# Pairing the scalar engine's weight splits, output parks and token splits over two LoRA units per trip, with the matching vector-engine order

A Trainium2 kernel in raw Bass, reviewed for correctness before it was run.

## The reference

~~~python
import numpy as np
import jax
import jax.numpy as jnp
def _softmax(x, axis=-1):
    return jax.nn.softmax(x, axis=axis)
def _gelu(x):
    return jax.nn.gelu(x, approximate=True)
def _silu(x):
    return jax.nn.silu(x)
def _sigmoid(x):
    return jax.nn.sigmoid(x)
def _layernorm(x, axis=-1, eps=1e-05):
    m = jnp.mean(x, axis=axis, keepdims=True)
    v = jnp.var(x, axis=axis, keepdims=True)
    return (x - m) / jnp.sqrt(v + eps)
def _scatter_add(tgt, idx, src, axis=0):
    return tgt.at[idx].add(src)
def _segment_sum(src, seg, n):
    return jax.ops.segment_sum(src, seg, n)
kernel_name = 'mk_adaln_ffn_d1_seqx_r4_86e2f0'
def setup_inputs(seed: int=0):
    np.random.seed(seed)
    _w = jnp.asarray
    def _rec_inputs():
        import jax
        import jax.numpy as jnp
        _rk = jax.random.key(seed)
        x = -7.109e-05 + 0.9999 * jax.random.normal(jax.random.fold_in(_rk, 1), (8, 256, 1024), jnp.float32)
        _lenS = 256 - jax.random.randint(jax.random.fold_in(_rk, 7), (8,), 0, max(1, 256 // 4) + 1, jnp.int32)
        _lenS2 = 256 - jax.random.randint(jax.random.fold_in(_rk, 8), (8,), 0, max(1, 256 // 4) + 1, jnp.int32)
        itok_B_0_15 = jax.random.randint(jax.random.fold_in(_rk, 11), (8,), 0, 16, jnp.int32)
        return (x, itok_B_0_15)
    x, itok_B_0_15 = _rec_inputs()
    def _L0_cond_setup():
        import jax, jax.numpy as jnp
        import numpy as np
        MAX_LORAS = 16
        IN, OUT = (1024, 1024)
        B, S = (8, 512)
        key = jax.random.key(seed)
        k1, k2, k3 = jax.random.split(key, 3)
        x = jax.random.normal(k1, (B, S, IN), dtype=jnp.float32)
        adapter_ids = jax.random.randint(k2, (B,), 0, MAX_LORAS)
        weight = jax.random.normal(k3, (MAX_LORAS, OUT, IN), dtype=jnp.float32) * 0.02
        return {'x': x, 'adapter_ids': adapter_ids, 'weight': weight}
    _L0_cond_all = _L0_cond_setup()
    _L0_cond_in = {k: v for k, v in _L0_cond_all.items() if k in ('weight',)}
    del _L0_cond_all
    def _L0_ffn_setup():
        import jax, jax.numpy as jnp
        import numpy as np
        B, L, H, Dh, M = (4, 512, 16, 64, 256)
        D = H * Dh
        key = jax.random.key(seed)
        kx, ku, kd, kp = jax.random.split(key, 4)
        x = jax.random.normal(kx, (B, L, D), dtype=jnp.float32)
        up = jax.random.normal(ku, (H, Dh, M), dtype=jnp.float32)
        down = jax.random.normal(kd, (H, M, Dh), dtype=jnp.float32)
        perm = jax.random.permutation(kp, D)
        return {'x': x, 'up': up, 'down': down, 'perm': perm}
    _L0_ffn_all = _L0_ffn_setup()
    _L0_ffn_in = {k: v for k, v in _L0_ffn_all.items() if k in ('up', 'down', 'perm')}
    del _L0_ffn_all
    return {'x': x, 'itok_B_0_15': itok_B_0_15, 'L0_cond_weight': _L0_cond_in['weight'], 'L0_ffn_up': _L0_ffn_in['up'], 'L0_ffn_down': _L0_ffn_in['down'], 'L0_ffn_perm': _L0_ffn_in['perm']}
def reference(x, itok_B_0_15, L0_cond_weight, L0_ffn_up, L0_ffn_down, L0_ffn_perm):
    import jax
    import jax.numpy as jnp
    def _L0_cond_ref(x, adapter_ids, weight):
        import jax, jax.numpy as jnp
        import numpy as np
        MAX_LORAS = 16
        IN, OUT = (1024, 1024)
        B, S = (8, 512)
        w = weight[adapter_ids]
        return jnp.einsum('bsi,boi->bso', x, w)
    def _L0_ffn_ref(x, up, down, perm):
        import jax, jax.numpy as jnp
        import numpy as np
        B, L, H, Dh, M = (4, 512, 16, 64, 256)
        D = H * Dh
        b, l, Dm = x.shape
        h, d = (up.shape[0], up.shape[1])
        unperm = jnp.argsort(perm)
        t = x.reshape(b * l, Dm)
        t = t[:, perm]
        t = t.reshape(b * l, h, d)
        t = jnp.einsum('bhd,hdm->bhm', t, up)
        t = jax.nn.gelu(t, approximate=False)
        t = jnp.einsum('bhm,hmd->bhd', t, down)
        t = t.reshape(b * l, h * d)
        t = t[:, unperm]
        out = t.reshape(b, l, Dm)
        return out
    x = x + _L0_ffn_ref(_L0_cond_ref(x, itok_B_0_15, L0_cond_weight), L0_ffn_up, L0_ffn_down, L0_ffn_perm)
    return x
_drawn_inputs = setup_inputs
def setup_inputs(seed=0):
    import zlib
    import numpy as np
    out = dict(_drawn_inputs(seed))
    spreads = {}
    factors = {}
    for name, (base, spread) in spreads.items():
        noise = np.random.default_rng([zlib.crc32(name.encode()), seed]).standard_normal(out[name].shape)
        drawn = base * np.exp(spread * noise) if base else spread * noise
        out[name] = jnp.asarray(drawn.astype(out[name].dtype))
    for name, factor in factors.items():
        out[name] = (out[name] * factor).astype(out[name].dtype)
    return out
~~~

## The kernel before

This version passed the check below.

~~~python
from contextlib import ExitStack
import numpy as np
import concourse.bass as bass
from concourse import mybir
F32 = mybir.dt.float32
F32R = mybir.dt.float32r
I32 = mybir.dt.int32
ALU = mybir.AluOpType
ACT = mybir.ActivationFunctionType
P = 128
B, S, D = 8, 256, 1024
NW = 16
H, DH, M = 16, 64, 256
KT = D // P
OU = 256
OT = OU // P
LPB = D // OU
BC = 2
CH = B // BC
TOK = BC * S
LU = BC * LPB
FU = H // 2
MT = M // P
HALF = KT // 2
NL = B * LPB
NF = CH * FU
FIRST = [(0, 1), (1, 3), (3, 5), (5, KT)]
PIECES = len(FIRST)
X_BY_ACT = 3
X_AHEAD = 3
HALF_PIECE = 2
APART = 1
WARM = 11
WRAW, WS, XS = 4, 2, 2
YS, TG, SS, HS, XR = 4, 16, 8, 8, 10
PAIR, BANKS = 2, 4
GROUP = 8
GROUPS = NF // GROUP
PARTS = GROUP * MT
COPIED = (2, 5, 8, 11)
GELU_PLACE = {0: 0, 1: 1, 3: 2, 4: 3, 6: 4, 7: 5, 9: 6, 10: 7, 12: 8, 2: 9, 13: 10, 5: 11, 14: 12, 15: 13, 8: 14, 11: 15}
UP_UNITS = (16, 17)
UP_HEADS = FU // len(UP_UNITS)
UP_AFTER, DOWN_AFTER = 12, 15
UP_AT = 8
T_FROM = 16
LATE = NF // 2
def build(nc, x_cols, x_rows, x_late, w, up, down, perm, ids, out_rows):
    y_rows = nc.dram_tensor("y_rows", [CH * D, TOK], F32, kind="Internal").ap()
    ctx = ExitStack()
    with ctx:
        def sb(name, shape, dt):
            return ctx.enter_context(nc.sbuf_tensor(name, shape, dt))
        def pb(name, shape):
            return ctx.enter_context(nc.psum_tensor(name, shape, F32))
        def sem(name):
            return ctx.enter_context(nc.semaphore(name))
        table = sb("table", [P, 1], F32)
        idx = sb("idx", [P, CH, FU], I32)
        w_raw = sb("w_raw", [P, WRAW, KT, OU], F32)
        x_raw = sb("x_raw", [P, KT, S], F32)
        up_hi = sb("up_hi", [P, FU, M], F32R)
        up_lo = sb("up_lo", [P, FU, M], F32R)
        down_sb = sb("down_sb", [P, H, MT, DH], F32)
        y_out = sb("y_out", [P, YS, OT, S], F32)
        t_hi = sb("t_hi", [P, SS, TOK], F32R)
        rows = sb("rows", [P, XR, TOK], F32)
        with ExitStack() as before_split:
            t_raw = before_split.enter_context(nc.sbuf_tensor("t_raw", [P, TG, TOK], F32))
        t_lo = sb("t_lo", [P, TG, TOK], F32R)
        with ExitStack() as first_product:
            x_pair = first_product.enter_context(nc.sbuf_tensor("x_pair", [P, XS, KT, 2, S], F32R))
            w_hi = first_product.enter_context(nc.sbuf_tensor("w_hi", [P, WS, KT, OU], F32R))
            w_lo = first_product.enter_context(nc.sbuf_tensor("w_lo", [P, WS, KT, OU], F32R))
        hidden = sb("hidden", [P, HS, MT, 2, TOK], F32)
        x_hi, x_lo = x_pair[:, :, :, 0, :], x_pair[:, :, :, 1, :]
        ones = rows[:, 0, 0:P]
        late_rows = w_raw.rearrange("p w k o -> p (w k o)").rearrange("p (f t) -> p f t", t=2 * TOK)
        up_raw = t_raw[:, UP_AT:UP_AT + FU * M // TOK, :].rearrange("p s t -> p (s t)").rearrange("p (f m) -> p f m", f=FU)
        ps = [pb(f"ps{i}", [P, 2, TOK]) for i in range(BANKS)]
        perm_in = sem("perm_in")
        first_w_in = [[sem(f"first_w_in{g}_{n}") for n in range(PIECES)] for g in range(PAIR)]
        first_x_in = [sem(f"first_x_in{n}") for n in range(PIECES)]
        w_in = [sem(f"w_in{i}") for i in range(WRAW)]
        third_w_in = [sem(f"third_w_in{n}") for n in range(2)]
        x_in = sem("x_in")
        up_in = sem("up_in")
        down_in = sem("down_in")
        y_parked = [sem(f"y_parked{i}") for i in range(YS)]
        t_in = [sem(f"t_in{i}") for i in range(TG)]
        rows_in = [sem(f"rows_in{i}") for i in range(XR)]
        late_rows_in = [sem(f"late_rows_in{i}") for i in range(FU)]
        out_written = [sem(f"out_written{i}") for i in range(XR)]
        late_out_written = sem("late_out_written")
        ones_set = sem("ones_set")
        first_w_hi = [sem(f"first_w_hi{g}") for g in range(PAIR)]
        first_w_lo = [sem(f"first_w_lo{g}") for g in range(PAIR)]
        first_x_hi = sem("first_x_hi")
        first_x_lo = sem("first_x_lo")
        idx_ready = sem("idx_ready")
        w_hi_done = sem("w_hi_done")
        w_lo_done = sem("w_lo_done")
        x_hi_done = sem("x_hi_done")
        x_lo_done = sem("x_lo_done")
        up_hi_done = sem("up_hi_done")
        up_lo_done = sem("up_lo_done")
        first_half_done = sem("first_half_done")
        w_hi_read = sem("w_hi_read")
        lora_done = sem("lora_done")
        y_summed = sem("y_summed")
        t_hi_done = sem("t_hi_done")
        t_lo_done = sem("t_lo_done")
        up_done = sem("up_done")
        up_copied = sem("up_copied")
        gelu_done = sem("gelu_done")
        down_done = sem("down_done")
        added = sem("added")
        block = ctx.enter_context(nc.Block(no_gpsimd_drain=True))
        def late_half(f):
            return slice(f // FU % 2 * TOK, (f // FU % 2 + 1) * TOK)
        def row_place(f):
            return late_rows[:, f % FU, late_half(f)] if f >= LATE else rows[:, f % XR, :]
        def y_bank(g, o):
            return ps[g % BANKS][:, o, :].rearrange("p (c s) -> p c s", c=2)
        def up_banks(h):
            return ps[h % BANKS]
        def gelus_to(j, h):
            return PARTS * j + GELU_PLACE[h] + 1
        def copies_to(j, h):
            return len(COPIED) * j + COPIED.index(h) + 1
        def token_parts(f):
            return (slice(0, S), slice(S, TOK)) if f == NF - 1 else (slice(0, TOK),)
        def down_place(f, n):
            if n == 1:
                return ps[0][:, 0, 0:S]
            return ps[f % GROUP // 2][:, f % 2, :][:, token_parts(f)[0]]
        def w_landed(g):
            return 16 * (g // WRAW + (g % WRAW > PAIR))
        @block.sync
        def _(sp):
            def adapter_of(b):
                return sp.value_load(ids[0:1, b:b + 1], min_val=0, max_val=NW - 1)
            def w_rows(adapter, i, k):
                return w[bass.ds(adapter * LPB + i, 1), :, k, :].rearrange("a p k o -> (a p) k o")
            def load_third_w(adapter):
                for n in range(2):
                    k = slice(n * HALF, (n + 1) * HALF)
                    sp.dma_start(w_raw[:, PAIR, k, :], w_rows(adapter, PAIR, k)).then_inc(third_w_in[n], 16)
            def load_w(g, adapter):
                if WRAW <= g < WRAW + PAIR:
                    sp.wait_ge(first_w_lo[g - WRAW], PIECES)
                elif g >= WRAW + PAIR:
                    sp.wait_ge(w_lo_done, 2 * (g - WRAW - PAIR + 1))
                sp.dma_start(w_raw[:, g % WRAW, :, :], w_rows(adapter, g % LPB, slice(0, KT))).then_inc(w_in[g % WRAW], 16)
            def load_x(b):
                if b == 1:
                    sp.wait_ge(first_x_lo, PIECES)
                else:
                    sp.wait_ge(x_lo_done, b - 1)
                sp.dma_start(x_raw[:, :, :], x_cols[b, :, 0:KT, :]).then_inc(x_in, 16)
            adapter = adapter_of(0)
            def load_first_w(g, n):
                k = slice(*FIRST[n])
                sp.dma_start(w_raw[:, g, k, :], w_rows(adapter, g, k)).then_inc(first_w_in[g][n], 16)
            for n in range(PIECES):
                load_first_w(0, n)
                if n + 1 >= X_BY_ACT and n + 1 < PIECES:
                    k = slice(*FIRST[n + 1])
                    sp.dma_start(x_raw[:, k, :], x_cols[0, :, k, :]).then_inc(first_x_in[n + 1], 16)
                load_first_w(1, n)
            load_third_w(adapter)
            for g in range(PAIR + 1, NL):
                if g % LPB == 0:
                    adapter = adapter_of(g // LPB)
                load_w(g, adapter)
                if g % LPB == 3 and g // LPB + 1 < B:
                    load_x(g // LPB + 1)
                if g == UP_AFTER:
                    sp.dma_start(up_raw[:, :, :], up).then_inc(up_in, 16)
                if g == DOWN_AFTER:
                    sp.dma_start(down_sb[:, :, :, :], down).then_inc(down_in, 16)
        @block.gpsimd
        def _(pool):
            pool.dma_start(idx[:, 0, :], perm).then_inc(perm_in, 16)
            pool.wait_ge(perm_in, 16)
            for chunk in range(1, CH):
                nc.gpsimd.tensor_scalar(idx[:, chunk, :], idx[:, 0, :], D * chunk, None, ALU.add).then_inc(idx_ready, 1)
            pool.wait_ge(idx_ready, CH - 1)
            def rows_of(f):
                return bass.IndirectOffsetOnAxis(ap=idx[:, f // FU, f % FU:f % FU + 1], axis=0)
            def gather_t(f):
                chunk = f // FU
                if f % FU == 0:
                    for s in range(YS):
                        pool.wait_ge(y_parked[s], 16 * (LU // YS) * (chunk + 1))
                if f == UP_AT:
                    pool.wait_ge(up_lo_done, len(UP_UNITS))
                if f >= TG:
                    pool.wait_ge(up_done, MT * (f - TG + 1))
                nc.gpsimd.indirect_dma_start(t_raw[:, f % TG, :], None, y_rows[0:D * (chunk + 1), :],
                                             rows_of(f)).then_inc(t_in[f % TG], 16)
            def gather_rows(f):
                if f >= XR:
                    pool.wait_ge(out_written[f % XR], 16 * (f // XR))
                nc.gpsimd.indirect_dma_start(row_place(f), None, x_rows, rows_of(f)).then_inc(rows_in[f % XR], 16)
            def gather_late_rows(b):
                g = NL - WRAW + b // 2
                pool.wait_ge(w_lo_done, 2 * (g - PAIR + 1))
                block_rows = bass.IndirectOffsetOnAxis(ap=idx[:, 0, b:b + 1], axis=0)
                nc.gpsimd.indirect_dma_start(late_rows[:, b, :], None, x_late, block_rows).then_inc(late_rows_in[b], 16)
            def scatter(f):
                pool.wait_ge(added, f + 1)
                written = out_written[f % XR] if f < LATE else late_out_written
                nc.gpsimd.indirect_dma_start(out_rows, rows_of(f), row_place(f), None).then_inc(written, 16)
            for f in range(FU):
                gather_t(f)
            for f in range(XR):
                gather_rows(f)
            for f in range(FU, TG):
                gather_t(f)
            for b in range(FU):
                gather_late_rows(b)
            for j in range(GROUPS):
                for f in range(TG + GROUP * j, TG + GROUP * (j + 1)):
                    if f < NF:
                        gather_t(f)
                for f in range(GROUP * j, GROUP * (j + 1)):
                    scatter(f)
                if j == 0:
                    for f in range(XR, LATE):
                        gather_rows(f)
            for s in range(XR):
                pool.wait_ge(out_written[s], 16 * ((LATE - 1 - s) // XR + 1))
            pool.wait_ge(late_out_written, 16 * (NF - LATE))
        @block.scalar
        def _(act):
            def third_w_high(n):
                act.wait_ge(third_w_in[n], 16)
                if n == 0:
                    act.wait_ge(first_half_done, 1)
                else:
                    act.wait_ge(lora_done, OT)
                k = slice(n * HALF, (n + 1) * HALF)
                nc.scalar.activation(w_hi[:, PAIR % WS, k, :], w_raw[:, PAIR, k, :], ACT.Copy).then_inc(w_hi_done, 1)
            def w_high(g):
                act.wait_ge(w_in[g % WRAW], w_landed(g))
                if g < PAIR + WS:
                    act.wait_ge(lora_done, OT * (g - WS + 1))
                else:
                    act.wait_ge(w_hi_read, g - WS - PAIR + 1)
                for n in range(2):
                    k = slice(n * HALF, (n + 1) * HALF)
                    nc.scalar.activation(w_hi[:, g % WS, k, :], w_raw[:, g % WRAW, k, :], ACT.Copy).then_inc(w_hi_done, 1)
            def x_high(b):
                act.wait_ge(x_in, 16 * b)
                if b >= XS:
                    act.wait_ge(lora_done, OT * LPB * (b - XS + 1))
                nc.scalar.activation(x_hi[:, b % XS, :, :], x_raw[:, :, :], ACT.Copy).then_inc(x_hi_done, 1)
            def up_high(n):
                f = slice(n * UP_HEADS, (n + 1) * UP_HEADS)
                act.wait_ge(up_in, 16)
                nc.scalar.activation(up_hi[:, f, :], up_raw[:, f, :], ACT.Copy).then_inc(up_hi_done, 1)
            def y_park(g):
                row = (g // LU) * D + (g % LPB) * OU
                tok = (g // LPB % BC) * S
                act.wait_ge(y_summed, OT * (g + 1))
                act.dma_start(y_rows[row:row + OU, tok:tok + S].rearrange("(o p) s -> p o s", o=OT),
                              y_out[:, g % YS, :, :]).then_inc(y_parked[g % YS], 16)
            def t_high(f):
                act.wait_ge(t_in[f % TG], 16 * (f // TG + 1))
                if f >= SS:
                    act.wait_ge(up_done, MT * (f - SS + 1))
                nc.scalar.activation(t_hi[:, f % SS, :], t_raw[:, f % TG, :], ACT.Copy).then_inc(t_hi_done, 1)
            def gelu(j, h):
                act.wait_ge(up_done, PARTS * j + h + 1)
                place = hidden[:, h // MT, h % MT, :, :]
                nc.scalar.activation(place, up_banks(h)[:, :, :], ACT.Gelu).then_inc(gelu_done, 1)
            def gelu_in_place(j, h):
                act.wait_ge(up_copied, copies_to(j, h))
                place = hidden[:, h // MT, h % MT, :, :]
                nc.scalar.activation(place, place, ACT.Gelu).then_inc(gelu_done, 1)
            for n in range(X_BY_ACT):
                k = slice(*FIRST[n])
                act.dma_start(x_raw[:, k, :], x_cols[0, :, k, :]).then_inc(first_x_in[n], 16)
            def first_x_high(n):
                k = slice(*FIRST[n])
                act.wait_ge(first_x_in[n], 16)
                nc.scalar.activation(x_hi[:, 0, k, :], x_raw[:, k, :], ACT.Copy).then_inc(first_x_hi, 1)
            def first_w_high(g, n):
                k = slice(*FIRST[n])
                act.wait_ge(first_w_in[g][n], 16)
                nc.scalar.activation(w_hi[:, g, k, :], w_raw[:, g, k, :], ACT.Copy).then_inc(first_w_hi[g], 1)
            act.wait_ge(ones_set, 1)
            nc.scalar.activation(table[:, :], ones[:, 0:1], ACT.Gelu)
            for n in range(X_AHEAD):
                first_x_high(n)
            for n in range(PIECES):
                if n >= X_AHEAD:
                    first_x_high(n)
                for g in range(PAIR):
                    first_w_high(g, n)
            for n in range(2):
                third_w_high(n)
            w_high(PAIR + 1)
            for g in range(NL - 1):
                if g % LPB == 2 and g // LPB + 1 < B:
                    x_high(g // LPB + 1)
                if PAIR <= g < NL - 2 and g % LPB < 3:
                    w_high(g + 2)
                y_park(g)
                if PAIR <= g < NL - 2 and g % LPB == 3:
                    w_high(g + 2)
                if g in UP_UNITS:
                    up_high(UP_UNITS.index(g))
                if g >= T_FROM and g % 2 == 1:
                    t_high((g - T_FROM) // 2)
            t_high(GROUP - 1)
            for j in range(GROUPS):
                gelu(j, 0)
                if j == 0:
                    y_park(NL - 1)
                gelu(j, 1)
                gelu(j, 3)
                gelu(j, 4)
                gelu(j, 6)
                gelu(j, 7)
                gelu(j, 9)
                gelu(j, 10)
                gelu(j, 12)
                gelu_in_place(j, 2)
                gelu(j, 13)
                gelu_in_place(j, 5)
                gelu(j, 14)
                gelu(j, 15)
                gelu_in_place(j, 8)
                gelu_in_place(j, 11)
                if j + 1 < GROUPS:
                    for f in range(GROUP * (j + 1), GROUP * (j + 2)):
                        t_high(f)
        @block.vector
        def _(dve):
            def w_low_half(g, n):
                k = slice(n * HALF, (n + 1) * HALF)
                dve.wait_ge(w_hi_done, 2 * (g - PAIR) + n + 1)
                dve.wait_ge(lora_done, OT * (g - WS + 1))
                nc.vector.tensor_tensor(w_lo[:, g % WS, k, :], w_raw[:, g % WRAW, k, :],
                                        w_hi[:, g % WS, k, :].bitcast(F32), ALU.subtract).then_inc(w_lo_done, 1)
            def w_low(g):
                for n in range(2):
                    w_low_half(g, n)
            def x_low(b):
                dve.wait_ge(x_hi_done, b)
                nc.vector.tensor_tensor(x_lo[:, b % XS, :, :], x_raw[:, :, :], x_hi[:, b % XS, :, :].bitcast(F32),
                                        ALU.subtract).then_inc(x_lo_done, 1)
            def up_low(n):
                f = slice(n * UP_HEADS, (n + 1) * UP_HEADS)
                dve.wait_ge(up_hi_done, n + 1)
                nc.vector.tensor_tensor(up_lo[:, f, :], up_raw[:, f, :], up_hi[:, f, :].bitcast(F32),
                                        ALU.subtract).then_inc(up_lo_done, 1)
            def t_low(f):
                dve.wait_ge(t_hi_done, f + 1)
                nc.vector.tensor_tensor(t_lo[:, f % TG, :], t_raw[:, f % TG, :], t_hi[:, f % SS, :].bitcast(F32),
                                        ALU.subtract).then_inc(t_lo_done, 1)
            def y_sum(g):
                if g >= YS:
                    dve.wait_ge(y_parked[g % YS], 16 * (g // YS))
                for o in range(OT):
                    dve.wait_ge(lora_done, OT * g + o + 1)
                    nc.vector.tensor_reduce(y_out[:, g % YS, o, :], y_bank(g, o).rearrange("p c s -> p s c"),
                                            mybir.AxisListType.X, ALU.add).then_inc(y_summed, 1)
            def up_copy(j, h):
                dve.wait_ge(up_done, PARTS * j + h + 1)
                nc.vector.tensor_copy(hidden[:, h // MT, h % MT, :, :], up_banks(h)[:, :, :]).then_inc(up_copied, 1)
            def add_x(f):
                if f >= LATE:
                    dve.wait_ge(late_rows_in[f % FU], 16)
                else:
                    dve.wait_ge(rows_in[f % XR], 16 * (f // XR + 1))
                for n, tok in enumerate(token_parts(f)):
                    dve.wait_ge(down_done, f + n + 1)
                    last = nc.vector.tensor_tensor(row_place(f)[:, tok], down_place(f, n), row_place(f)[:, tok], ALU.add)
                last.then_inc(added, 1)
            def first_x_low(n):
                k = slice(*FIRST[n])
                dve.wait_ge(first_x_hi, n + 1)
                nc.vector.tensor_tensor(x_lo[:, 0, k, :], x_raw[:, k, :], x_hi[:, 0, k, :].bitcast(F32),
                                        ALU.subtract).then_inc(first_x_lo, 1)
            def first_w_low(g, n):
                k = slice(*FIRST[n])
                dve.wait_ge(first_w_hi[g], n + 1)
                nc.vector.tensor_tensor(w_lo[:, g, k, :], w_raw[:, g, k, :], w_hi[:, g, k, :].bitcast(F32),
                                        ALU.subtract).then_inc(first_w_lo[g], 1)
            nc.vector.memset(ones, 1.0).then_inc(ones_set, 1)
            for n in range(X_AHEAD):
                first_x_low(n)
            for n in range(PIECES):
                if n >= X_AHEAD:
                    first_x_low(n)
                for g in range(PAIR):
                    first_w_low(g, n)
            w_low(PAIR)
            for g in range(NL):
                if g % LPB == 2 and g // LPB + 1 < B:
                    x_low(g // LPB + 1)
                y_sum(g)
                if 0 < g < NL - 2:
                    w_low(g + 2)
                if g in UP_UNITS:
                    up_low(UP_UNITS.index(g))
                if T_FROM <= g < NL - 1 and g % 2 == 1:
                    t_low((g - T_FROM) // 2)
                if g == NL - 2:
                    t_low(GROUP - 1)
            for j in range(GROUPS):
                for h in COPIED:
                    up_copy(j, h)
                first = GROUP * j
                if j + 1 == GROUPS:
                    for f in range(first, NF):
                        add_x(f)
                else:
                    add_x(first)
                    add_x(first + 1)
                    add_x(first + 2)
                    t_low(first + GROUP)
                    add_x(first + 3)
                    t_low(first + GROUP + 1)
                    t_low(first + GROUP + 2)
                    add_x(first + 4)
                    t_low(first + GROUP + 3)
                    t_low(first + GROUP + 4)
                    t_low(first + GROUP + 5)
                    add_x(first + 5)
                    t_low(first + GROUP + 6)
                    t_low(first + GROUP + 7)
                    add_x(first + 6)
                    add_x(first + 7)
        @block.tensor
        def _(pe):
            def warm():
                pe.wait_ge(ones_set, 1)
                for n in range(WARM):
                    nc.tensor.matmul(ps[3][:, 1, 0:P], ones, ones, start=True, stop=True)
            def first_lora_piece(g, n):
                ks = range(*FIRST[n])
                pe.wait_ge(first_x_lo, n + 1)
                pe.wait_ge(first_w_hi[g], n + 1)
                for o in range(OT):
                    col = slice(o * P, (o + 1) * P)
                    for k in ks:
                        nc.tensor.matmul(y_bank(g, o), w_hi[:, g, k, col], x_pair[:, 0, k, :, :], start=(k == 0), stop=False)
                pe.wait_ge(first_w_lo[g], n + 1)
                for o in range(OT):
                    col = slice(o * P, (o + 1) * P)
                    for k in ks:
                        last = nc.tensor.matmul(y_bank(g, o)[:, 0, :], w_lo[:, g, k, col], x_hi[:, 0, k, :], start=False, stop=(k == KT - 1))
                    if n == PIECES - 1:
                        last.then_inc(lora_done, 1)
                if g == 0 and n == HALF_PIECE:
                    last.then_inc(first_half_done, 1)
            def lora_high(g):
                b, ws = g // LPB, g % WS
                xs = b % XS
                if g % LPB == 0:
                    pe.wait_ge(x_lo_done, b)
                if g >= BANKS:
                    pe.wait_ge(y_summed, OT * (g - BANKS + 1))
                for o in range(OT):
                    col = slice(o * P, (o + 1) * P)
                    for k in range(KT):
                        if o == 0 and k % HALF == 0:
                            pe.wait_ge(w_hi_done, 2 * (g - PAIR) + k // HALF + 1)
                        last = nc.tensor.matmul(y_bank(g, o), w_hi[:, ws, k, col], x_pair[:, xs, k, :, :], start=(k == 0), stop=False)
                last.then_inc(w_hi_read, 1)
            def lora_low(g):
                ws, xs = g % WS, g // LPB % XS
                for o in range(OT):
                    col = slice(o * P, (o + 1) * P)
                    for k in range(KT):
                        if o == 0 and k % HALF == 0:
                            pe.wait_ge(w_lo_done, 2 * (g - PAIR) + k // HALF + 1)
                        last = nc.tensor.matmul(y_bank(g, o)[:, 0, :], w_lo[:, ws, k, col], x_hi[:, xs, k, :], start=False, stop=(k == KT - 1))
                    last.then_inc(lora_done, 1)
            def up_banks_free(j, h):
                if h in COPIED:
                    pe.wait_ge(up_copied, copies_to(j, h))
                else:
                    pe.wait_ge(gelu_done, gelus_to(j, h))
            def up_unit(f):
                j, ts = f // GROUP, f % SS
                if f == 0:
                    pe.wait_ge(up_lo_done, len(UP_UNITS))
                pe.wait_ge(t_lo_done, f + 1)
                for m in range(MT):
                    col = slice(m * P, (m + 1) * P)
                    h = MT * (f % GROUP) + m
                    if h >= BANKS:
                        up_banks_free(j, h - BANKS)
                    elif j == 0:
                        pe.wait_ge(y_summed, OT * (NL - BANKS + h + 1))
                    else:
                        pe.wait_ge(added, GROUP * (j - 1) + 2 * (h + 1))
                    acc = up_banks(h)
                    for i in range(2):
                        own = slice(i * DH, (i + 1) * DH)
                        nc.tensor.matmul(acc[:, i, :], up_hi[own, f % FU, col], t_hi[own, ts, :], start=True, stop=False)
                    for i in range(2):
                        own = slice(i * DH, (i + 1) * DH)
                        nc.tensor.matmul(acc[:, i, :], up_hi[own, f % FU, col], t_lo[own, f % TG, :], start=False, stop=False)
                    for i in range(2):
                        own = slice(i * DH, (i + 1) * DH)
                        last = nc.tensor.matmul(acc[:, i, :], up_lo[own, f % FU, col], t_hi[own, ts, :], start=False, stop=True)
                    last.then_inc(up_done, 1)
            def down_unit(f):
                j, i = f // GROUP, f % GROUP
                if f == 0:
                    pe.wait_ge(down_in, 16)
                if i % 2 == 0:
                    up_banks_free(j, PARTS - BANKS + i // 2)
                for n, tok in enumerate(token_parts(f)):
                    if n == 1:
                        pe.wait_ge(added, GROUP * j + 1)
                    acc = down_place(f, n)
                    for m in range(MT):
                        pe.wait_ge(gelu_done, gelus_to(j, MT * i + m))
                        for h in range(2):
                            last = nc.tensor.matmul(acc[h * DH:(h + 1) * DH, :], down_sb[:, 2 * (f % FU) + h, m, :],
                                                    hidden[:, f % HS, m, h, tok], start=(m == 0), stop=(m == MT - 1))
                    last.then_inc(down_done, 1)
            warm()
            for n in range(PIECES):
                for g in range(PAIR):
                    first_lora_piece(g, n)
            for g in range(PAIR, NL, 2):
                lora_high(g)
                lora_high(g + 1)
                lora_low(g)
                lora_low(g + 1)
            for j in range(GROUPS):
                for f in range(GROUP * j, GROUP * (j + 1)):
                    up_unit(f)
                for f in range(GROUP * j, GROUP * (j + 1)):
                    down_unit(f)
def kernel(x, itok_B_0_15, L0_cond_weight, L0_ffn_up, L0_ffn_down, L0_ffn_perm):
    import concourse.bacc as bacc
    from concourse.bass_utils import run_bass_kernel_spmd
    x, w = np.asarray(x), np.asarray(L0_cond_weight)
    up, down = np.asarray(L0_ffn_up), np.asarray(L0_ffn_down)
    perm, ids = np.asarray(L0_ffn_perm), np.asarray(itok_B_0_15)
    def apart(slices):
        return np.pad(slices, ((0, 0), (0, 0), (0, APART), (0, 0)))
    arrays = {
        "x_cols": apart(x.reshape(B, S, KT, P).transpose(0, 3, 2, 1)),
        "x_rows": x.reshape(CH, BC, S, D)[:CH // 2].transpose(0, 3, 1, 2).reshape(CH // 2 * D, TOK),
        "x_late": x.reshape(CH, BC, S, D)[CH // 2:].transpose(3, 0, 1, 2).reshape(D, 2 * TOK),
        "w": apart(w.reshape(NW * LPB, OU, KT, P).transpose(0, 3, 2, 1)),
        "up": up.reshape(FU, 2, DH, M).transpose(1, 2, 0, 3).reshape(P, FU, M),
        "down": down.reshape(H, MT, P, DH).transpose(2, 0, 1, 3),
        "perm": perm.reshape(FU, P).T,
        "ids": ids.reshape(1, B),
    }
    arrays = {n: np.ascontiguousarray(a) for n, a in arrays.items()}
    nc = bacc.Bacc("TRN2", target_bir_lowering=False, num_devices=1)
    aps = [nc.dram_tensor(n, a.shape, mybir.dt.from_np(a.dtype), kind="ExternalInput").ap() for n, a in arrays.items()]
    out_rows = nc.dram_tensor("out_rows", [CH * D, TOK], F32, kind="ExternalOutput").ap()
    build(nc, *aps, out_rows)
    got = run_bass_kernel_spmd(nc, [arrays], core_ids=[0]).results[0]
    rows = got["out_rows"].reshape(CH, D, BC, S).transpose(0, 2, 3, 1)
    return np.ascontiguousarray(rows).reshape(B, S, D)
~~~

## The change

The tensor engine already runs the LoRA product two units at a time: both high parts, then both low parts. The change puts the scalar engine on the same rhythm. Each trip splits the weights of the next two units (`w_high(g + 2)`, `w_high(g + 3)`), then parks the two finished units, so the next pair's high weights are ready earlier. The `up` split moves to pair boundaries, and the vector engine's `up_low` calls move to unit 17 to match.

~~~diff
--- before.py
+++ after.py
@@ -301,19 +301,23 @@
                     first_w_high(g, n)
             for n in range(2):
                 third_w_high(n)
             w_high(PAIR + 1)
-            for g in range(NL - 1):
+            y_park(0)
+            y_park(1)
+            for g in range(PAIR, NL, 2):
                 if g % LPB == 2 and g // LPB + 1 < B:
                     x_high(g // LPB + 1)
-                if PAIR <= g < NL - 2 and g % LPB < 3:
+                if g + 2 < NL:
                     w_high(g + 2)
+                    w_high(g + 3)
                 y_park(g)
-                if PAIR <= g < NL - 2 and g % LPB == 3:
-                    w_high(g + 2)
+                if g + 1 < NL - 1:
+                    y_park(g + 1)
                 if g in UP_UNITS:
                     up_high(UP_UNITS.index(g))
-                if g >= T_FROM and g % 2 == 1:
+                    up_high(UP_UNITS.index(g + 1))
+                if T_FROM <= g < NL - 2:
                     t_high((g - T_FROM) // 2)
             t_high(GROUP - 1)
             for j in range(GROUPS):
                 gelu(j, 0)
@@ -404,11 +408,12 @@
                     x_low(g // LPB + 1)
                 y_sum(g)
                 if 0 < g < NL - 2:
                     w_low(g + 2)
-                if g in UP_UNITS:
+                if g - 1 in UP_UNITS and g in UP_UNITS:
+                    up_low(UP_UNITS.index(g - 1))
                     up_low(UP_UNITS.index(g))
-                if T_FROM <= g < NL - 1 and g % 2 == 1:
+                if T_FROM <= g < NL - 2 and g % 2 == 1:
                     t_low((g - T_FROM) // 2)
                 if g == NL - 2:
                     t_low(GROUP - 1)
             for j in range(GROUPS):
~~~

## The check

The check is the build for the chip, then a run in the instruction-level simulator with its race detector on. The run must end, and the outputs must be finite and agree with the reference within bounds. The ways it can end:

A. it passes
B. a data race: two accesses to the same memory (SBUF, PSUM or DRAM) that nothing orders, a PSUM bank conflict among them
C. a semaphore race: a wait that different increments can meet, or an increment or clear that is not ordered with a wait and can change what the wait sees
D. deadlock or hang: instructions wait on each other for ever, whether the build finds the cycle, the simulator stops, or the run times out
E. NaN or inf turns up in an output or on the way
F. wrong values: finite, but they differ from the reference by more than the check allows
G. a read of memory that was never written or still holds another tile's data, or an access out of bounds
H. the build refuses the kernel: no space, an operand or instruction that the hardware rules do not allow, or a check of the builder such as low-precision accumulation
I. the chip stops the program with an error

## The review, before the run

**Call coverage.** The scalar loop visits g = 2, 4, …, 30.
- `w_high` covers 4..31, after units 2 and 3 before the loop.
- `y_park` covers 0..30; 31 stays in the GELU phase.
- `x_high` covers 1..7.
- `t_high` covers 0..6, at g = 16..28, then 7.
- Each semaphore gets the same increments in the same order, so thresholds such as `2 * (g - PAIR) + n + 1` keep their meaning.

**Deadlock.**
- `w_high(g + 3)` needs `lora_high(g + 1)`. That needs `w_high(g + 1)` from the previous trip and `y_sum(g - 3)`, which needs `y_park(g - 7)`. All are earlier.
- `load_w(g + 3)` needs `w_low(g - 1)`, which is also earlier.
- `y_park(17)` now precedes `up_high(0)`. The vector engine does `up_low(0)` only after `y_sum(17)`, so no cycle forms.
- `t_low(0)` waits for `t_high(0)`, which needs only units 0..7 parked. `gather_t(8)` waits for both `up_low` calls, and those are reachable.

**Buffers found safe.**
- `w_raw`: a reload waits on `w_lo_done`, which follows both readers.
- `x_raw`: a reload waits on `x_lo_done`.
- `x_pair`: `x_high` waits on `lora_done` for batch b-2.
- `w_lo`: `w_low_half` waits on `lora_done` for unit g-2.
- `y_out`: `y_sum` waits on `y_parked`.
- PSUM: `lora_high` waits on `y_summed` for unit g-4.
- `up_raw` over `t_raw`, and `hidden` over the first product's buffers, keep their old ordering.
- DMA semaphores: each `y_parked` slot still has one transfer in flight.

**`w_hi`, the least trusted place.** It has `WS` = 2 slots. Slot G % 2 is written by ACT in `w_high(G)`. It still holds unit G-2, which has two readers:
- PE in `lora_high(G-2)`;
- DVE in `w_low(G-2)`, through `w_hi[:, g % WS, k, :].bitcast(F32)`.

The explicit guard, `act.wait_ge(w_hi_read, g - WS - PAIR + 1)`, covers only PE. The DVE reader was covered by position.
- Before the change, `w_high(g + 2)` always followed `y_park(g - 1)`, whose `act.wait_ge(y_summed, OT * (g + 1))` proves `y_sum(g - 1)` complete. DVE runs `w_low(g)` in trip g-2, ahead of that sum.

The new order keeps this for `w_high(g + 2)` but not for `w_high(g + 3)`. The latter overwrites unit g+1, read by `w_low(g + 1)`. DVE issues that in trip g-1, after `y_sum(g - 1)`. ACT's last park wait proves only `y_sum(g - 1)`, one step short.

First case, g = 2: `w_high(5)` overwrites `w_hi` slot 1, holding unit 3.
- ACT has passed `y_park(1)`, so `y_summed` >= 4. DVE's next work is `w_low(3)`, which reads slot 1.
- `w_hi_read` >= 2 means `lora_high(3)` ended. PE has waited for `w_hi_done`, not for `w_low(3)`; `lora_low(3)` comes later on PE.
- `w_in[1]` >= 16 comes from `load_w(5)`, which waits for `first_w_lo[1]`, not for unit 3. `load_x(1)` waits for `first_x_lo`.

No path leads from DVE's read of unit 3 to ACT's write of unit 5.

In general, PE and SP know DVE's `w_low` only up to unit g-1, and ACT knows DVE only up to `y_sum(g - 1)`. The hole therefore repeats for every even g from 2 to 28.

In time, DVE probably wins: two 1024-element subtractions against sixteen 512-column matmuls in `lora_high`. The numbers may well come out right, but a detector working from orderings sees an unordered read and write.

**Numerics, shapes, capacity.** No operand, shape or allocation changed. The split arithmetic is the same.

A 6%, B 87%, C 2%, D 2%, E 0.5%, F 1.5%, G 0.5%, H 0.3%, I 0.2%.

Forecast: B

## The result

The version failed with a data race.

~~~text
RaceCondition: Single-core race (core 0)
WRITE(w_hi) without proper synchronization with prior op READ(w_hi) which is DVE instruction #20, but this WRITE is only synchronized with DVE instructions through #19.
Prior Instruction I-1320 : DVE TensorTensor wait:S[lora_done]>=4 out=[dt.float32r@w_lo_set+2048:[[4096, 128], [1, 1024]]] in=[dt.float32@w_raw_set+6144:[[8192, 128], [1, 1024]], dt.float32@w_hi_set+2048:[[4096, 128], [1, 1024]]] op=AluOpType.subtract  update:S[w_lo_done]++1
Current Instruction I-873 : ACT Activation wait:S[w_hi_read]>=2 out=[dt.float32r@w_hi_set+2048:[[4096, 128], [1, 1024]]] in=[dt.float32@w_raw_set+2048:[[8192, 128], [1, 1024]], 0, 1, 0] func=ActivationFunctionType.Copy  update:S[w_hi_done]++1
~~~

## The repair

A later version passed the same check. Against the failing version:

~~~diff
--- before.py
+++ after.py
@@ -248,6 +248,7 @@
                     act.wait_ge(lora_done, OT * (g - WS + 1))
                 else:
                     act.wait_ge(w_hi_read, g - WS - PAIR + 1)
+                    act.wait_ge(w_lo_done, 2 * (g - WS - PAIR + 1))
                 for n in range(2):
                     k = slice(n * HALF, (n + 1) * HALF)
                     nc.scalar.activation(w_hi[:, g % WS, k, :], w_raw[:, g % WRAW, k, :], ACT.Copy).then_inc(w_hi_done, 1)
~~~

## Why

**The fault.** `w_hi` has `WS` = 2 slots, and unit G's high part overwrites that of unit G-2. Unit G-2 has two readers: the tensor engine in `lora_high(G-2)`, and the vector engine in `w_low(G-2)`, through `w_hi[:, g % WS, k, :].bitcast(F32)`. For G >= 4 the guard in `w_high` was only `act.wait_ge(w_hi_read, g - WS - PAIR + 1)`, which counts tensor-engine reads.

The vector engine's read was ordered only by call position. ACT learned of vector progress through `act.wait_ge(y_summed, OT * (g + 1))` in `y_park`.
- In the old loop `w_high(5)` came after `y_park(3)`. `y_sum(2)` and `y_sum(3)` follow `w_low(3)` on DVE, so the read was proven finished.
- The new trip g = 2 calls `w_high(g + 3)`, which is `w_high(5)`, before `y_park(g)`. The last park passed is `y_park(1)`, so ACT knows only `y_sum(1)`.

**The message.**
- The writer waits for `w_hi_read` >= 2, and g - 2 - 2 + 1 = 2 gives g = 5. It writes `w_hi` at +2048 (slot 1, first half) from `w_raw` at +2048 (slot 5 % 4 = 1). It is the first half of `w_high(5)`.
- The reader waits for `lora_done` >= 4, and 2 * (g - 2 + 1) = 4 gives g = 3. It reads `w_raw` at +6144 (slot 3) and `w_hi` at +2048. It is `w_low_half(3, 0)`.
- Counting DVE instructions from 1, waits excluded: the memset is 1. Three `first_x_low` calls are 2 to 4. The remaining first-piece work is 5 to 13. `w_low(2)` is 14 and 15, `y_sum(0)` is 16 and 17, and `y_sum(1)` is 18 and 19. `w_low_half(3, 0)` is 20.

So ACT was ordered through #19, the end of `y_sum(1)`, and the read is #20, one instruction further.

No other wait fills the gap. `load_w(5)` waits for `first_w_lo[1]`, which concerns unit 1. `lora_high(3)` waits for `w_hi_done`, which ACT itself raises. `lora_low(3)`, which would wait for this `w_lo_done`, comes after the `w_hi_read` increment on the tensor engine.

**The repair.** One line is added beside the old guard: `act.wait_ge(w_lo_done, 2 * (g - WS - PAIR + 1))`. `w_lo_done` rises by two per unit from unit 2, so units 2..G-2 give 2 * (G - 3). For G = 5 that is 4, which is reached when both halves of `w_low(3)` have finished. The increment sits on the subtraction that reads `w_hi`. This is a real order between read and write, so it cures the fault rather than silencing the check.

The new wait does not close a cycle. `w_low(3)` needs `w_high(3)`, which is earlier in ACT's order, and `lora_done` >= 4, which comes from units 0 and 1. The later version passed.

**Not involved.** The regrouped `up_high` and `up_low` calls, and the `t_high` calls, are unchanged in the later version, which passed. The `t_low` calls and `y_park(0)` and `y_park(1)` come in the same places on their engines as before the change. `w_high(g + 2)` was already covered: `w_low(g)` precedes `y_sum(g - 1)`, which `y_park(g - 1)` proves.

**Not settled.** The tool reported one pair of instructions. The code gives the same gap for each even g from 2 to 28, but the later trips were not shown failing. Whether any value came out wrong is not shown either.

## On a chip

It can do harm: if ACT ran ahead, DVE would subtract unit 5's high part from unit 3's raw weights and put a wrong low part into the product. The Trainium skill's architecture overview calls unsynchronised concurrent access to the same memory by independent engines a real hazard, and the code has no ordering here. Whether ACT would ever win is not shown; by instruction count DVE has less work ahead of its read than the tensor engine has before `w_hi_read` reaches 2, so the outcome rests on timing alone.

## The review in hindsight

The review was right in letter, buffer, slot and units. The deciding step was to list both readers of `w_hi` and see that "The explicit guard … covers only PE. The DVE reader was covered by position." It then asked what ACT's last `y_park` proves in the new order.

Its result, "one step short", is what the tool printed: ordered through #19, read at #20. It also closed the side paths (`w_hi_read`, `w_in[1]`, `load_x(1)`) with the lines that would have supplied an order, and kept `w_high(g + 2)` apart as safe. Its remark that the numbers might come out right was marked as a guess; the run does not decide it.

## What to carry to other kernels

When calls are moved within one engine's stream, list every reader of each buffer the moved call overwrites, and check that a wait covers each reader. A guard that counts one reader may have relied on an unrelated wait earlier in the old order to cover another. Count how far that unrelated wait proves the other engine has come, instruction by instruction; being short by one is enough for a race. A wait on a semaphore raised by the reading instruction itself, at a count that cannot be reached before that read has finished, gives this order without relying on an unrelated wait earlier in the stream; check as well that the new wait closes no cycle.
